# conv_pass: regrouping the outer-product units and their PSUM evacuation from two tiles to four

A Trainium2 kernel in raw Bass, reviewed for correctness before it was run.

## The reference

~~~python
import numpy as np
import jax
import jax.numpy as jnp
def _softmax(x, axis=-1):
    return jax.nn.softmax(x, axis=axis)
def _gelu(x):
    return jax.nn.gelu(x, approximate=True)
def _silu(x):
    return jax.nn.silu(x)
def _sigmoid(x):
    return jax.nn.sigmoid(x)
def _layernorm(x, axis=-1, eps=1e-05):
    m = jnp.mean(x, axis=axis, keepdims=True)
    v = jnp.var(x, axis=axis, keepdims=True)
    return (x - m) / jnp.sqrt(v + eps)
def _scatter_add(tgt, idx, src, axis=0):
    return tgt.at[idx].add(src)
def _segment_sum(src, seg, n):
    return jax.ops.segment_sum(src, seg, n)
kernel_name = 'mk_gnn_resnorm_d4_gnn_r16_f038f3'
def setup_inputs(seed: int=0):
    np.random.seed(seed)
    _w = jnp.asarray
    def _rec_inputs():
        import jax
        import jax.numpy as jnp
        _gk = jax.random.key(seed)
        x = 0.4998 + 0.2888 * jax.random.normal(jax.random.fold_in(_gk, 1), (6250, 32), jnp.float32)
        src = jax.random.randint(jax.random.fold_in(_gk, 2), (200000,), 0, 6250, jnp.int32)
        dst = jnp.minimum((6250 * jax.random.uniform(jax.random.fold_in(_gk, 3), (200000,)) ** 2.0).astype(jnp.int32), 99999)
        _o = jnp.argsort(dst, stable=True)
        src = src[_o]
        dst = dst[_o]
        edge_attr_32 = -0.00010739 + 0.99994 * jax.random.normal(jax.random.fold_in(_gk, 12), (200000, 32), jnp.float32)
        edge_weight = jax.random.uniform(jax.random.fold_in(_gk, 14), (200000,), jnp.float32, 0.0, 1)
        return (x, src, dst, edge_attr_32, edge_weight)
    x, src, dst, edge_attr_32, edge_weight = _rec_inputs()
    def _L0_gnn_setup():
        import jax, jax.numpy as jnp
        import numpy as np
        NUM_LAYERS = 3
        ALPHA = 0.9
        N_NODES = 6250
        N_CLASSES = 32
        N_EDGES = 200000
        def _gcn_norm(edge_index, edge_weight, num_nodes):
            row, col = (edge_index[0], edge_index[1])
            deg = jax.ops.segment_sum(edge_weight, col, num_segments=num_nodes)
            deg_inv_sqrt = jnp.where(deg > 0, jax.lax.rsqrt(jnp.maximum(deg, 1e-38)), 0.0)
            return deg_inv_sqrt[row] * edge_weight * deg_inv_sqrt[col]
        key = jax.random.key(seed)
        k1, k2, k3 = jax.random.split(key, 3)
        y = jax.random.uniform(k1, (N_NODES, N_CLASSES), dtype=jnp.float32)
        edge_index = jax.random.randint(k2, (2, N_EDGES), 0, N_NODES, dtype=jnp.int64)
        edge_weight = jax.random.uniform(k3, (N_EDGES,), dtype=jnp.float32)
        return {'y': y, 'edge_index': edge_index, 'edge_weight': edge_weight}
    _L0_gnn_all = _L0_gnn_setup()
    _L0_gnn_in = {k: v for k, v in _L0_gnn_all.items() if k in ()}
    del _L0_gnn_all
    def _L1_gnn_setup():
        import jax, jax.numpy as jnp
        import numpy as np
        N_NODES = 6250
        N_EDGES = 25000
        D = 32
        EH = 128
        STEPS = 6
        def _gru_cell(x, h, wih, whh, bih, bhh):
            gi = x @ wih.T + bih
            gh = h @ whh.T + bhh
            ir, iz, inn = jnp.split(gi, 3, axis=-1)
            hr, hz, hn = jnp.split(gh, 3, axis=-1)
            r = jax.nn.sigmoid(ir + hr)
            z = jax.nn.sigmoid(iz + hz)
            n = jnp.tanh(inn + r * hn)
            return (1.0 - z) * n + z * h
        key = jax.random.key(seed)
        ks = jax.random.split(key, 12)
        s = 0.05
        return {'n_feat': jax.random.normal(ks[0], (N_NODES, D), jnp.float32), 'e_feat': jax.random.normal(ks[1], (N_EDGES, D), jnp.float32), 'src': jax.random.randint(ks[2], (N_EDGES,), 0, N_NODES, jnp.int32), 'dst': jax.random.randint(ks[3], (N_EDGES,), 0, N_NODES, jnp.int32), 'lin0_w': jax.random.normal(ks[4], (D, D), jnp.float32) * s, 'lin0_b': jnp.zeros((D,), jnp.float32), 'en1_w': jax.random.normal(ks[5], (EH, D), jnp.float32) * s, 'en1_b': jnp.zeros((EH,), jnp.float32), 'en2_w': jax.random.normal(ks[6], (D * D, EH), jnp.float32) * s, 'en2_b': jnp.zeros((D * D,), jnp.float32), 'conv_bias': jnp.zeros((D,), jnp.float32), 'gru_wih': jax.random.normal(ks[7], (3 * D, D), jnp.float32) * s, 'gru_whh': jax.random.normal(ks[8], (3 * D, D), jnp.float32) * s, 'gru_bih': jnp.zeros((3 * D,), jnp.float32), 'gru_bhh': jnp.zeros((3 * D,), jnp.float32)}
    _L1_gnn_all = _L1_gnn_setup()
    _L1_gnn_in = {k: v for k, v in _L1_gnn_all.items() if k in ('lin0_w', 'lin0_b', 'en1_w', 'en1_b', 'en2_w', 'en2_b', 'conv_bias', 'gru_wih', 'gru_whh', 'gru_bih', 'gru_bhh')}
    del _L1_gnn_all
    def _L2_gnn_setup():
        import jax, jax.numpy as jnp
        import numpy as np
        N_NODES = 6250
        key = jax.random.key(seed)
        k1, k2, k3, k4 = jax.random.split(key, 4)
        features = jax.random.normal(k1, (N_NODES, 32), dtype=jnp.float32)
        src = jax.random.randint(k2, (100000,), 0, N_NODES, dtype=jnp.int64)
        dst = jax.random.randint(k3, (100000,), 0, N_NODES, dtype=jnp.int64)
        weight = jax.random.normal(k4, (32, 32), dtype=jnp.float32) * (1.0 / np.sqrt(32.0))
        bias = jnp.zeros((32,), dtype=jnp.float32)
        return {'features': features, 'src': src, 'dst': dst, 'weight': weight, 'bias': bias}
    _L2_gnn_all = _L2_gnn_setup()
    _L2_gnn_in = {k: v for k, v in _L2_gnn_all.items() if k in ('weight', 'bias')}
    del _L2_gnn_all
    def _L3_gnn_setup():
        import jax, jax.numpy as jnp
        import numpy as np
        key = jax.random.key(seed)
        k1, k2 = jax.random.split(key)
        N, E, F = (6250, 100000, 32)
        edge_index = jax.random.randint(k1, (2, E), 0, N, dtype=jnp.int64)
        input_feature = jax.random.normal(k2, (N, F), dtype=jnp.float32)
        return {'edge_index': edge_index, 'input_feature': input_feature}
    _L3_gnn_all = _L3_gnn_setup()
    _L3_gnn_in = {k: v for k, v in _L3_gnn_all.items() if k in ()}
    del _L3_gnn_all
    return {'x': x, 'src': src, 'dst': dst, 'edge_attr_32': edge_attr_32, 'edge_weight': edge_weight, 'L1_gnn_lin0_w': _L1_gnn_in['lin0_w'], 'L1_gnn_lin0_b': _L1_gnn_in['lin0_b'], 'L1_gnn_en1_w': _L1_gnn_in['en1_w'], 'L1_gnn_en1_b': _L1_gnn_in['en1_b'], 'L1_gnn_en2_w': _L1_gnn_in['en2_w'], 'L1_gnn_en2_b': _L1_gnn_in['en2_b'], 'L1_gnn_conv_bias': _L1_gnn_in['conv_bias'], 'L1_gnn_gru_wih': _L1_gnn_in['gru_wih'], 'L1_gnn_gru_whh': _L1_gnn_in['gru_whh'], 'L1_gnn_gru_bih': _L1_gnn_in['gru_bih'], 'L1_gnn_gru_bhh': _L1_gnn_in['gru_bhh'], 'L2_gnn_weight': _L2_gnn_in['weight'], 'L2_gnn_bias': _L2_gnn_in['bias']}
def reference(x, src, dst, edge_attr_32, edge_weight, L1_gnn_lin0_w, L1_gnn_lin0_b, L1_gnn_en1_w, L1_gnn_en1_b, L1_gnn_en2_w, L1_gnn_en2_b, L1_gnn_conv_bias, L1_gnn_gru_wih, L1_gnn_gru_whh, L1_gnn_gru_bih, L1_gnn_gru_bhh, L2_gnn_weight, L2_gnn_bias):
    import jax
    import jax.numpy as jnp
    def _L0_gnn_ref(y, edge_index, edge_weight):
        import jax, jax.numpy as jnp
        import numpy as np
        NUM_LAYERS = 3
        ALPHA = 0.9
        N_NODES = 6250
        N_CLASSES = 32
        N_EDGES = 200000
        def _gcn_norm(edge_index, edge_weight, num_nodes):
            row, col = (edge_index[0], edge_index[1])
            deg = jax.ops.segment_sum(edge_weight, col, num_segments=num_nodes)
            deg_inv_sqrt = jnp.where(deg > 0, jax.lax.rsqrt(jnp.maximum(deg, 1e-38)), 0.0)
            return deg_inv_sqrt[row] * edge_weight * deg_inv_sqrt[col]
        num_nodes = y.shape[0]
        row, col = (edge_index[0], edge_index[1])
        norm = _gcn_norm(edge_index, edge_weight, num_nodes)
        res = (1.0 - ALPHA) * y
        out = y
        for _ in range(NUM_LAYERS):
            msg = norm[:, None] * out[row]
            agg = jax.ops.segment_sum(msg, col, num_segments=num_nodes)
            out = jnp.clip(agg * ALPHA + res, 0.0, 1.0)
        return out
    def _L1_gnn_ref(n_feat, e_feat, src, dst, lin0_w, lin0_b, en1_w, en1_b, en2_w, en2_b, conv_bias, gru_wih, gru_whh, gru_bih, gru_bhh):
        import jax, jax.numpy as jnp
        import numpy as np
        N_NODES = 6250
        N_EDGES = 25000
        D = 32
        EH = 128
        STEPS = 6
        def _gru_cell(x, h, wih, whh, bih, bhh):
            gi = x @ wih.T + bih
            gh = h @ whh.T + bhh
            ir, iz, inn = jnp.split(gi, 3, axis=-1)
            hr, hz, hn = jnp.split(gh, 3, axis=-1)
            r = jax.nn.sigmoid(ir + hr)
            z = jax.nn.sigmoid(iz + hz)
            n = jnp.tanh(inn + r * hn)
            return (1.0 - z) * n + z * h
        n_nodes = n_feat.shape[0]
        out = jax.nn.relu(n_feat @ lin0_w.T + lin0_b)
        h = out
        eh = jax.nn.relu(e_feat @ en1_w.T + en1_b)
        w_e = (eh @ en2_w.T + en2_b).reshape(-1, D, D)
        for _ in range(STEPS):
            msg = jnp.einsum('ei,eio->eo', out[src], w_e)
            agg = jax.ops.segment_sum(msg, dst, num_segments=n_nodes) + conv_bias
            m = jax.nn.relu(agg)
            h = _gru_cell(m, h, gru_wih, gru_whh, gru_bih, gru_bhh)
            out = h
        return out
    def _L2_gnn_ref(features, src, dst, weight, bias):
        import jax, jax.numpy as jnp
        import numpy as np
        N_NODES = 6250
        n = features.shape[0]
        ones = jnp.ones(src.shape[0], dtype=features.dtype)
        deg_out = jax.ops.segment_sum(ones, src, num_segments=n)
        deg_in = jax.ops.segment_sum(ones, dst, num_segments=n)
        norm_src = jax.lax.rsqrt(jnp.maximum(deg_out, 1.0))
        norm_dst = jax.lax.rsqrt(jnp.maximum(deg_in, 1.0))
        h = features * norm_src[:, None]
        msgs = h[src]
        agg = jax.ops.segment_sum(msgs, dst, num_segments=n)
        agg = agg * norm_dst[:, None]
        out = agg @ weight + bias
        return jax.nn.relu(out)
    def _L3_gnn_ref(edge_index, input_feature):
        import jax, jax.numpy as jnp
        import numpy as np
        N = input_feature.shape[0]
        row, col = (edge_index[0], edge_index[1])
        w = jnp.where(row != col, 1.0, 0.0).astype(input_feature.dtype)
        loop = jnp.arange(N, dtype=row.dtype)
        row_f = jnp.concatenate([row, loop])
        col_f = jnp.concatenate([col, loop])
        w_f = jnp.concatenate([w, jnp.ones((N,), dtype=input_feature.dtype)])
        deg = jax.ops.segment_sum(w_f, col_f, num_segments=N)
        dis = jnp.where(deg > 0, jax.lax.rsqrt(deg), 0.0)
        ew = dis[row_f] * w_f * dis[col_f]
        out = jax.ops.segment_sum(ew[:, None] * input_feature[row_f], col_f, num_segments=N)
        return out
    edge_index = jnp.stack([src, dst])
    x = _layernorm(x + _L0_gnn_ref(x, edge_index, edge_weight), axis=-1)
    x = _layernorm(x + _L1_gnn_ref(x, edge_attr_32, src, dst, L1_gnn_lin0_w, L1_gnn_lin0_b, L1_gnn_en1_w, L1_gnn_en1_b, L1_gnn_en2_w, L1_gnn_en2_b, L1_gnn_conv_bias, L1_gnn_gru_wih, L1_gnn_gru_whh, L1_gnn_gru_bih, L1_gnn_gru_bhh), axis=-1)
    x = _layernorm(x + _L2_gnn_ref(x, src, dst, L2_gnn_weight, L2_gnn_bias), axis=-1)
    x = _layernorm(x + _L3_gnn_ref(edge_index, x), axis=-1)
    return x
_drawn_inputs = setup_inputs
def setup_inputs(seed=0):
    import zlib
    import numpy as np
    out = dict(_drawn_inputs(seed))
    spreads = {'L1_gnn_lin0_b': (0.0, 0.1),
     'L1_gnn_en1_b': (0.0, 0.1),
     'L1_gnn_en2_b': (0.0, 0.1),
     'L1_gnn_conv_bias': (0.0, 0.1),
     'L1_gnn_gru_bih': (0.0, 0.1),
     'L1_gnn_gru_bhh': (0.0, 0.1),
     'L2_gnn_bias': (0.0, 0.1)}
    factors = {}
    for name, (base, spread) in spreads.items():
        noise = np.random.default_rng([zlib.crc32(name.encode()), seed]).standard_normal(out[name].shape)
        drawn = base * np.exp(spread * noise) if base else spread * noise
        out[name] = jnp.asarray(drawn.astype(out[name].dtype))
    for name, factor in factors.items():
        out[name] = (out[name] * factor).astype(out[name].dtype)
    return out
~~~

## The kernel before

This version passed the check below.

Parts that the change does not touch are left out, as marked.

~~~python
from contextlib import ExitStack, contextmanager
import concourse.bass as bass
from concourse import mybir
from concourse.alu_op_type import AluOpType as ALU
F32 = mybir.dt.float32
BF16 = mybir.dt.bfloat16
F16 = mybir.dt.float16
I32 = mybir.dt.int32
U32 = mybir.dt.uint32
ACT = mybir.ActivationFunctionType
AX = mybir.AxisListType.X
P = 128
NODES, D, EDGES, K = 6250, 32, 200000, 128
EQ, ET = 125, 1600
NQ, NM = 98, 64
WN = 8
NC = NM // WN
NB, PW = 4, 16
HI, LO = 49, 16
NW = HI * LO
TC, L, BODIES = 16, 4, 38
TP = L * TC * BODIES
TS = TC // 2
JC, JBODIES = 8, 49
JT = L * JC * JBODIES
RING = 64
AT = TS + 1
EC, BATCHES = 8, L * BODIES
OQ, OC = 128, 19
PAD = TP - (EDGES - 1) // P - NW
GATE = 4 * D
META = 5
ROW = META + D
STEPS0, STEPS1, ALPHA, EPS = 3, 6, 0.9, 1e-5
ST, SBODIES = 16, 50
HT, HBODIES = 40, 20
RT = ET // 16
BLOCKS = NQ * NM // P
CODES, CELLS = BLOCKS * WN, BLOCKS * P
SLOTS, THIRDS, HOTS = NW // LO, 3, 4
FULL = NODES // NM
REST = NODES - FULL * NM
assert EQ * ET == EDGES and TP >= EDGES // P + NW and JT * P >= EDGES and JT % 4 == 0 and OQ * OC == TP and NW == NQ * NC and 2 * EC == TC and NB * PW == NM
@contextmanager
def phase(nc, *names):
    with ExitStack() as ctx:
        sems = [ctx.enter_context(nc.semaphore(n)) for n in names]
# ... lines 48 to 80 left out
def prepare_edges(nc, m, src, dst, weight):
    with phase(nc, "edges_in", "prep", "iotas") as (block, edges_in, prep, iotas):
# ... lines 83 to 93 left out
        def _(dve):
            do = Chain(dve, prep)
            do(nc.vector.memset(m.zeros[:, :], 0.0))
            V = nc.vector
# ... lines 98 to 192 left out
def place_windows(nc, m):
    with phase(nc, "placed", "scanned", "split_up", "numbered", "kept") as (
            block, placed, scanned, split_up, numbered, kept):
        @block.vector
        def _(dve):
            do = Chain(dve, placed)
            V = nc.vector
# ... lines 200 to 248 left out
def scatter_rows(nc, m, attr):
    attr_v = attr.rearrange("(q t) f -> q t f", t=ET)
    with phase(nc, "row_meta", "hots", "compared", "based", "added", "taken", "started", "used", "attr_a", "attr_b",
# ... lines 252 to 287 left out
        def _(dve):
            V = nc.vector
# ... lines 290 to 377 left out
def unpack_rows(nc, m):
    slots_v = m.slots.rearrange("(s t) r -> s (t r)", t=TP)
    with phase(nc, "rows_a", "rows_b", "rows_c", "rows_d", "meta_kept", "masked", "degs", "deg_sb",
# ... lines 381 to 383 left out
        def _(sp):
            with sp.Fori(0, BODIES) as i:
                for h in range(L):
                    n = i * L + h
# ... lines 388 to 393 left out
        def _(dve):
            V = nc.vector
            dve.sem_inc(meta_kept, 2 * L)
            with dve.Fori(0, BODIES) as i:
                for h in range(L):
                    n = i * L + h
# ... lines 400 to 410 left out
        def _(pe):
            pe.sem_inc(degs, L)
            with pe.Fori(0, BODIES) as i:
                for h in range(L):
                    n = i * L + h
# ... lines 416 to 424 left out
        def _(act):
            act.sem_inc(deg_sb, 2)
            for i in peeled(act, BODIES):
                for h in range(L):
                    n = i * L + h
# ... lines 430 to 434 left out
            for h in range(L):
                act.wait_ge(deg_out[h], BODIES * 16)
def close_up_sources(nc, m):
    with phase(nc, "numbers", "counted", "turned", "turned_sb", "placed", "summed", "moved", "reached", "totalled",
# ... lines 439 to 451 left out
        def _(dve):
            V = nc.vector
# ... lines 454 to 511 left out
def node_degrees(nc, m):
    with phase(nc, "deg_in", "named", "summed", "copied", "rooted", "own") as (
# ... lines 514 to 530 left out
        def _(dve):
            V = nc.vector
# ... lines 533 to 556 left out
def name_cells(nc, m):
    T = L * TC
    with phase(nc, "filled", "win_out", "win_in", "placed", "coded") as (block, filled, win_out, win_in, placed, coded):
        @block.sync
        def _(sp):
# ... lines 562 to 566 left out
            sp.wait_ge(win_out, 32)
            sp.dma_start(m.all_win[0:BODIES, 0:T],
                         m.win_dram[2 * TC:2 * TC + TP].rearrange("(i e) -> i e", e=T)).then_inc(win_in, 16)
            ends = m.win_dram.rearrange("(b e) -> b e", e=TC)[:, TC - 1:TC]
# ... lines 571 to 576 left out
        def _(dve):
            V = nc.vector
# ... lines 579 to 584 left out
            step(V.tensor_scalar(m.cell_j[:, :], m.cell_i[:, :], 7, 3, ALU.logical_shift_right, ALU.logical_shift_left))
            step(V.tensor_copy(m.cell[:, :], m.cell_j[:, :]))
            step(V.tensor_tensor(m.cell[:, :], m.cell[:, :], meta[:, :, 0], ALU.add))
            step(V.tensor_tensor(m.cell[:, :], m.cell[:, :], meta[:, :, 2], ALU.mult))
            step(V.tensor_scalar_add(code[:, :, 4], m.cell[:, :], -1.0))
            step(V.tensor_scalar(m.cell_j[:, :], m.cell_i[:, :], P - 1, None, ALU.bitwise_and))
            step(V.tensor_copy(code[:, :, 5], m.cell_j[:, :]))
            step(V.tensor_copy(m.codes[:, :], m.iota[:, 0:CODES]))
            do = Chain(dve, placed)
            dve.wait_ge(win_in, 48)
            do(V.tensor_scalar_min(m.all_win[:, :], m.all_win[:, :], float(NW - 1)))
            do(V.tensor_copy(m.all_i[:, :], m.all_win[:, :]))
            do(V.tensor_scalar(m.all_slot[:, :], m.all_i[:, :], 4, 0xffff, ALU.logical_shift_right, ALU.bitwise_and))
            do(V.tensor_copy(m.slot[:, :], m.all_slot[:, :]))
            do(V.tensor_scalar(m.all_i[:, :], m.all_i[:, :], LO - 1, 3, ALU.bitwise_and, ALU.logical_shift_left))
            do(V.tensor_copy(m.all_win[:, :], m.all_i[:, :]))
            done = m.slot[:, T:T + L]
            flush = m.flush_f.rearrange("i (g k) -> i g k", k=3)
            do(V.tensor_tensor(flush[:, :, 2], m.slot[:, T + L:T + 2 * L], done, ALU.is_gt))
            do(V.tensor_scalar_add(done, done, 1.0))
            do(V.tensor_scalar_mul(flush[:, :, 1], done, float(P)))
            do(V.tensor_scalar_mul(m.third[:, :], m.slot[:, :], 43.0))
            do(V.tensor_copy(m.all_i[:, :], m.third[:, :]))
            do(V.tensor_scalar(m.all_i[:, :], m.all_i[:, :], 7, 0xffff, ALU.logical_shift_right, ALU.bitwise_and))
            do(V.tensor_copy(m.third[:, :], m.all_i[:, :]))
            do(V.scalar_tensor_tensor(m.third[:, :], m.third[:, :], -float(THIRDS), m.slot[:, :], ALU.mult, ALU.add))
            do(V.tensor_scalar_mul(m.third[:, :], m.third[:, :], float(CELLS)))
            do(V.tensor_copy(flush[:, :, 0], m.third[:, T:T + L]))
            do(V.tensor_copy(m.flush_at[:, :], m.flush_f[:, :]))
            do(V.tensor_tensor(m.third[:, 0:T], m.third[:, 0:T], m.all_win[:, 0:T], ALU.add))
            do(V.tensor_copy(m.place_at[:, :], m.third[0:BODIES, 0:T]))
def ring_rows(nc, m, engine, i, h, q):
    first = (2 * h + q) * AT
    table = bass.at_runtime_partition(m.ring_at[0:1, first:first + AT], i)
    _, places = nc.values_load_multi_w_load_instructions(
        table, engines=[engine], min_val=0, max_val=(RING - 1) * D,
        skip_runtime_bounds_check_because="place_windows keeps every place within the ring and every block below JT // JC")
    return places
def gather_rows(nc, m, pool, got, landed, room, held):
    for b in range(JT // JC):
        if b >= RING // JC:
            pool.wait_ge(room, b - RING // JC + 1)
            hold(pool, held)
        elif b >= L:
            pool.wait_ge(landed, b - L + 1)
            hold(pool, held)
        for t in range(JC):
            row = b * JC + t
            nc.gpsimd.indirect_dma_start(
                m.xg_ring[:, row % RING * D:(row % RING + 1) * D], None, m.node_dram,
                bass.IndirectOffsetOnAxis(ap=m.src_c[:, row:row + 1], axis=0)).then_inc(got[b % L], 16)
def count_blocks(nc, m, sp, got, landed, copied, room):
    for i in peeled(sp, JBODIES):
        if not is_first(i):
            table = bass.at_runtime_partition(m.need_at[0:1, 0:L], i - 1)
            _, need = nc.values_load_multi_w_load_instructions(
                table, engines=[mybir.EngineType.SP], min_val=0, max_val=2 * L * BODIES - 1,
                skip_runtime_bounds_check_because="close_up_sources keeps every number between 0 and that of the last half batch")
        for j in range(L):
            sp.wait_ge(got[j], i * 16 * JC + 16 * JC)
            sp.sem_inc(landed, 1)
            if not is_first(i):
                sp.wait_ge(copied, (need[j] & 511) + 1)
                sp.sem_inc(room, 1)
def conv_pass(nc, m, after):
    U = TC // 2
    with phase(nc, "got_a", "got_b", "got_c", "got_d", "eh_a", "eh_b", "st_a", "st_b", "st_c", "st_d", "landed", "room",
               "copied", "masked", "twinned", "made", "summed", "g_done", "g_sb", "s_sb", "grouped", "pj_sb", "folded",
               "out_sb", "held_dve", "held_pool") as (block, *sems):
        got, eh_in, stored = sems[0:4], sems[4:6], sems[6:10]
        (landed, room, copied, masked, twinned, made, summed, g_done, g_sb, s_sb, grouped, pj_sb, folded, out_sb,
         held_dve, held_pool) = sems[10:26]
        def skewed(eng, *steps, tail=None, behind=0):
            for i in peeled(eng, BODIES, ahead=2, behind=behind):
                for h in range(L):
                    for f, lag in steps:
                        if h >= lag:
                            f(i, i * L + h - lag, h - lag)
                        elif not is_first(i):
                            f(i - 1, i * L + h - lag, h - lag + L)
            if tail is not None:
                tail()
            for late in range(max(lag for _, lag in steps)):
                for f, lag in steps:
                    if lag > late:
                        h = L + late - lag
                        f(BODIES - 1, (BODIES - 1) * L + h, h)
        @block.gpsimd
        def _(pool):
            gather_rows(nc, m, pool, got, landed, room, held_pool)
        @block.sync
        def _(sp):
            count_blocks(nc, m, sp, got, landed, copied, room)
        @block.vector
        def _(dve):
            V = nc.vector
            dve.sem_inc(made, 2 * L)
            def meta(n, word):
                return m.meta_t[:, bass.ds(n * TC * 3, TC * 3)].rearrange("s (t r) -> s t r", r=3)[:, :, word]
            def prepare(i, n, h):
                dve.wait_ge(summed, n + 1)
                dve.wait_ge(made, 2 * n + 2)
                V.tensor_tensor(m.mask[h], meta(n, 0).unsqueeze(2).broadcast_to([P, TC, WN]),
                                m.node1[:, :].unsqueeze(1).broadcast_to([P, TC, WN]),
                                ALU.is_equal).then_inc(masked, 1)
                V.tensor_tensor(m.mask_ps[h], meta(n, 0).unsqueeze(2).broadcast_to([P, TC, WN]),
                                m.node1[:, :].unsqueeze(1).broadcast_to([P, TC, WN]),
                                ALU.is_equal).then_inc(twinned, 1)
                for q in range(2):
                    places = ring_rows(nc, m, mybir.EngineType.DVE, i, h, q)
                    dve.wait_ge(landed, (places[TS] & 255) + 1)
                    hold(dve, held_dve)
                    for t in range(TS):
                        c = V.tensor_copy(m.xs[h][:, (q * TS + t) * D:(q * TS + t + 1) * D], m.xg_ring[:, bass.ds(places[t], D)])
                    c.then_inc(copied, 1)
            def spread_half(q):
                def spread(i, n, h):
                    tiles = slice(q * TS, (q + 1) * TS)
                    dve.wait_ge(twinned, n + 1)
                    dve.wait_ge(copied, 2 * n + q + 1)
                    dve.wait_ge(g_done, (n - 1 + L) * U + (q + 1) * U // 2)
                    V.tensor_tensor(
                        m.spread[q],
                        m.xs[h].rearrange("s (t i) -> s t i", i=D)[:, tiles, :].unsqueeze(3)
                        .broadcast_to([P, TS, D, WN]),
                        m.mask_ps[h][:, tiles, :].unsqueeze(2).broadcast_to([P, TS, D, WN]),
                        ALU.mult).then_inc(made, 1)
                return spread
            skewed(dve, (spread_half(0), 1), (prepare, 0), (spread_half(1), 1))
        @block.tensor
        def _(pe):
            mm = nc.tensor.matmul
            pe.sem_inc(summed, L)
            pe.sem_inc(folded, L)
            pe.sem_inc(grouped, 4)
            pe.sem_inc(g_done, L * U)
            def sum_rows(i, n, h):
                pe.wait_ge(copied, 2 * n + 2)
                pe.wait_ge(masked, n + 1)
                pe.wait_ge(s_sb, n * 4 + 1)
                for a in range(TC // 4):
                    s = mm(m.ps_s[:, a, :, :], m.xs[h][:, a * P:(a + 1) * P], m.mask[h][:, 4 * a:4 * a + 4, :],
                           start=True, stop=True)
                s.then_inc(summed, 1)
            def group(matmuls, pair):
                for x in matmuls:
                    d, j = x // 4, x % 4
                    last = mm(m.ps_pj[D * j:D * (j + 1), :], m.en2[:, x, :], m.g[pair][:, x, :, :],
                              start=(d == 0), stop=(d == D // 4 - 1))
                return last
            def outer(i, n, h):
                pe.wait_ge(eh_in[h % 2], i * 32 + h // 2 * 16 + 16)
                for u in range(U):
                    if u % (U // 2) == 0:
                        pe.wait_ge(made, 2 * n + u // (U // 2) + 1 + 2 * L)
                    pe.wait_ge(g_sb, n * U + u + 1)
                    for v in range(2):
                        t = 2 * u + v
                        o = mm(m.ps_pair[u % 4][:, v, :, :], m.eh[h % 2][:, t * K:(t + 1) * K],
                               m.spread[t // TS][:, t % TS, :, :], start=True, stop=True)
                    o.then_inc(g_done, 1)
                    if is_first(i) and h < 2:
                        continue
                    if u == U // 2 - 1:
                        if h % 2 == 0:
                            pe.wait_ge(g_sb, n * U + 4)
                            pe.wait_ge(pj_sb, n + 2)
                        first = (h % 2) * D // 2
                        last = group(range(first, first + D // 2), 1 - h // 2)
                        if h % 2 == 1:
                            last.then_inc(grouped, 2)
            def last_group():
                pe.wait_ge(g_sb, BODIES * L * U + 4)
                pe.wait_ge(pj_sb, BODIES * L + 2)
                group(range(D), 1).then_inc(grouped, 2)
            def fold(i, n, h):
                pe.wait_ge(s_sb, n * 4 + 5)
                pe.wait_ge(pj_sb, n - h % 2 + 6)
                pe.wait_ge(out_sb, n + 1)
                mm(m.ps_out, m.pj[h // 2][:, (h % 2) * P:(h % 2 + 1) * P], m.fold, start=True, stop=False)
                mm(m.ps_out, m.s[h], after, start=False, stop=True).then_inc(folded, 1)
            skewed(pe, (fold, 4), (sum_rows, 0), (outer, 0), tail=last_group)
        @block.scalar
        def _(act):
            copy = ACT.Copy
            act.sem_inc(s_sb, 1)
            act.sem_inc(out_sb, 1)
            act.sem_inc(g_sb, 4)
            act.sem_inc(pj_sb, 4)
            def copy_sums(i, n, h):
                act.wait_ge(summed, n + 1 + L)
                act.wait_ge(folded, n + 1)
                for j in range(4):
                    rows = slice(D * j, D * (j + 1))
                    nc.scalar.activation(m.s_diag[h][rows, :, j, :],
                                         m.ps_s[rows, :, j, :], copy).then_inc(s_sb, 1)
            def fetch_eh(n, h):
                act.dma_start(m.eh[h % 2], m.eh_dram[:, bass.ds(n * TC * K, TC * K)]).then_inc(eh_in[h % 2], 16)
            def copy_outer(i, n, h):
                for u in range(U):
                    act.wait_ge(g_done, (n + L) * U + u + 1)
                    t = (h % 2) * TC + 2 * u
                    nc.scalar.activation(m.g[h // 2][:, :, t:t + 2, :],
                                         m.ps_pair[u % 4].rearrange("k t i n -> k i t n"), copy).then_inc(g_sb, 1)
                if not (is_last(i, BODIES) and h >= L - 2):
                    act.wait_ge(g_done, (n + L) * U + U)
                    fetch_eh(n + 2, h)
            def copy_groups(i, n, h):
                if h % 2 == 0:
                    return
                act.wait_ge(grouped, n + 5)
                act.wait_ge(folded, n - 3 + L)
                nc.scalar.activation(m.pj[h // 2], m.ps_pj, copy).then_inc(pj_sb, 2)
            def store(i, n, h):
                act.wait_ge(folded, n + 1 + L)
                wait_after_first(act, stored[h], i * 16)
                nc.scalar.activation(m.part[h], m.ps_out, copy).then_inc(out_sb, 1)
                act.wait_ge(out_sb, n + 2)
                act.dma_start(m.part_dram[bass.ds(n * TC * WN, TC * WN), :], m.part[h]).then_inc(stored[h], 16)
            for h in range(2):
                fetch_eh(h, h)
            skewed(act, (store, 4), (copy_sums, 0), (copy_outer, 0), (copy_groups, 2), behind=1)
            for h in range(L):
                act.wait_ge(stored[h], BODIES * 16)
def plain_pass(nc, m, weight, after, encode=None):
    per = 2 if weight is not None else 1
    with phase(nc, "got_a", "got_b", "got_c", "got_d", "st_a", "st_b", "st_c", "st_d", "landed", "room", "copied", "masked",
               "summed", "s_sb", "folded", "out_sb", "held_act", "held_pool", "attr_a", "attr_b", "eh_a", "eh_b", "unpacked",
               "turned", "turned_sb", "encoded", "biased", "relu") as (block, *sems):
        got, stored, (landed, room, copied, masked, summed, s_sb, folded, out_sb, held_act, held_pool) = (
            sems[0:4], sems[4:8], sems[8:18])
        attr_in, eh_out, (unpacked, turned, turned_sb, encoded, biased, relu) = sems[18:20], sems[20:22], sems[22:28]
        slots_v = m.slots.rearrange("(s t) r -> s (t r)", t=TP)
        def skewed(eng, *steps):
            for i in peeled(eng, BODIES, ahead=2):
                for h in range(L):
                    for f, lag in steps:
                        if h >= lag:
                            f(i, i * L + h - lag, h - lag)
                        elif not is_first(i):
                            f(i - 1, i * L + h - lag, h - lag + L)
            for late in range(max(lag for _, lag in steps)):
                for f, lag in steps:
                    if lag > late:
                        h = L + late - lag
                        f(BODIES - 1, (BODIES - 1) * L + h, h)
        @block.gpsimd
        def _(pool):
            gather_rows(nc, m, pool, got, landed, room, held_pool)
        @block.sync
        def _(sp):
            count_blocks(nc, m, sp, got, landed, copied, room)
        @block.scalar
        def _(act):
            def copy_rows(i, n, h):
                for q in range(2):
                    places = ring_rows(nc, m, mybir.EngineType.Activation, i, h, q)
                    if q == 0:
                        act.wait_ge(summed, n + 1)
                        hold(act, held_act)
                    act.wait_ge(landed, (places[TS] & 255) + 1)
                    hold(act, held_act)
                    for t in range(TS):
                        c = nc.scalar.activation(m.xs[h][:, (q * TS + t) * D:(q * TS + t + 1) * D],
                                                 m.xg_ring[:, bass.ds(places[t], D)], ACT.Copy)
                    c.then_inc(copied, 1)
            def store(i, n, h):
                act.wait_ge(out_sb, n + 2)
                hold(act, held_act)
# ... lines 854 to 859 left out
            def store_eh(i, n, h):
                act.wait_ge(relu, n + 2)
                hold(act, held_act)
                act.dma_start(m.eh_dram[:, bass.ds(n * EC * K + encode * BATCHES * EC * K, EC * K)],
                              m.eh[h % 2][:, 0:EC * K]).then_inc(eh_out[h % 2], 16)
            if encode is not None:
                skewed(act, (fetch_attr, 0), (copy_rows, 0), (store, 4), (store_eh, 4))
                for h in range(2):
                    act.wait_ge(eh_out[h], BODIES * 32)
            else:
                skewed(act, (copy_rows, 0), (store, 4))
            for h in range(L):
                act.wait_ge(stored[h], BODIES * 16)
        @block.vector
        def _(dve):
            V = nc.vector
# ... lines 876 to 907 left out
            def rectify(i, n, h):
# ... lines 909 to 911 left out
                else:
                    wait_after_first(dve, eh_out[h % 2], i * 32)
                out = m.eh[h % 2][:, 0:EC * K]
                V.tensor_tensor(out.rearrange("s (g x) -> s g x", g=2), m.ps_eh[h % 2],
                                m.en1_b[:, :].unsqueeze(1).broadcast_to([P, 2, 4 * K]), ALU.add).then_inc(biased, 1)
# ... lines 917 to 961 left out
def adjacency_pass(nc, m):
    with phase(nc, "win_in", "kept", "cleared") as (block, win_in, kept, cleared):
# ... lines 964 to 968 left out
        def _(dve):
            V = nc.vector
# ... lines 971 to 976 left out
    with phase(nc, "got_a", "got_b", "got_c", "got_d", "st_a", "st_b", "st_c", "st_d", "landed", "room", "copied", "masked",
# ... lines 978 to 982 left out
        def skewed(eng, *steps):
            for i in peeled(eng, BODIES, ahead=2):
                for h in range(L):
                    for f, lag in steps:
# ... lines 987 to 990 left out
            for late in range(max(lag for _, lag in steps)):
                for f, lag in steps:
                    if lag > late:
                        h = L + late - lag
                        f(BODIES - 1, (BODIES - 1) * L + h, h)
        @block.gpsimd
        def _(pool):
# ... lines 998 to 1002 left out
        def _(act):
# ... lines 1004 to 1040 left out
            skewed(act, (copy_and_flush, 0), (copy_sums, 1), (copy_out, 2))
            flush(BODIES, BATCHES, 0)
            act.wait_ge(flushed[1], 8 * BATCHES)
            act.dma_start(m.cells_dram[0:P, :], m.cells[:, 0:CELLS]).then_inc(flushed[1], 16)
            act.wait_ge(flushed[0], 8 * BATCHES)
            act.wait_ge(flushed[1], 8 * BATCHES + 16)
            for h in range(L):
                act.wait_ge(stored[h], BODIES * 16)
        @block.vector
        def _(dve):
            V = nc.vector
# ... lines 1052 to 1202 left out
def layer_norm(nc, m, do, to_act, from_act, x, y):
    V = nc.vector
# ... lines 1205 to 1222 left out
def load_everything(nc, m, x, w):
# ... lines 1224 to 1258 left out
    with phase(nc, "own") as (block, own):
        @block.vector
        def _(dve):
            do = Chain(dve, own)
            V = nc.vector
# ... lines 1264 to 1266 left out
def propagate(nc, m):
# ... lines 1268 to 1277 left out
    def step(encode):
# ... lines 1279 to 1283 left out
        with phase(nc, "ready", "stored", "own") as (block, ready, stored, own):
            @block.vector
            def _(dve):
                V = nc.vector
# ... lines 1288 to 1355 left out
def gru(nc, m):
    gates = m.gates.rearrange("q (m g) -> q m g", g=GATE)
    part = lambda j: gates[:, :, j * D:(j + 1) * D]
    with phase(nc, "biased", "relu", "turned", "turned_sb", "gate_ps", "gate_sb", "sig", "pre_n", "tanh",
# ... lines 1360 to 1362 left out
        def _(dve):
            V = nc.vector
# ... lines 1365 to 1431 left out
                sp.dma_start(m.own_dram.rearrange("(q m) f -> q (m f)", m=NM), m.h).then_inc(own_stored, 16)
                sp.wait_ge(own_stored, 16)
def graph_conv(nc, m):
    scale_and_store(nc, m, m.inv_out, m.own_edges)
    dense_pass(nc, m, m.own_dram, m.w2)
    with phase(nc, "own") as (block, own):
        @block.vector
        def _(dve):
            V = nc.vector
            do = Chain(dve, own)
            for c in range(NB):
                do(V.tensor_tensor(feats(m.h[:, c * PW * D:(c + 1) * PW * D]), feats(m.agg[c]),
                                   by_node(m.inv_in[:, c * PW:(c + 1) * PW], PW), ALU.mult))
            do(V.tensor_tensor(feats(m.h), feats(m.h), by_feature(m.b2), ALU.add))
            do(V.tensor_scalar_max(m.h, m.h, 0.0))
    norm_phase(nc, m)
def self_loop_conv(nc, m):
    scale_and_store(nc, m, m.inv_self)
    dense_pass(nc, m, m.node_dram, m.fold)
    with phase(nc, "own") as (block, own):
        @block.vector
        def _(dve):
            V = nc.vector
            do = Chain(dve, own)
            for c in range(NB):
                do(V.tensor_tensor(feats(m.h[:, c * PW * D:(c + 1) * PW * D]), feats(m.agg[c]),
                                   by_node(m.inv_self[:, c * PW:(c + 1) * PW], PW), ALU.mult))
    norm_phase(nc, m)
def store_result(nc, m, out):
    with phase(nc, "stored") as (block, stored):
        @block.sync
        def _(sp):
            sp.dma_start(out[0:FULL * NM, :].rearrange("(q m) f -> q (m f)", m=NM),
                         m.x[0:FULL, :]).then_inc(stored, 16)
            sp.dma_start(out[FULL * NM:NODES, :].rearrange("(q m) f -> q (m f)", q=1),
                         m.x[FULL:FULL + 1, 0:REST * D]).then_inc(stored, 16)
            sp.wait_ge(stored, 32)
def build(nc, x, src, dst, attr, weight, w, out):
    m = Mem()
    with ExitStack() as whole:
        def make(stack):
            def sb(name, shape, dt=F32, halves=0):
                if halves:
                    return [stack.enter_context(nc.sbuf_tensor(f"sb_{name}{i}", shape, dt))[:] for i in range(halves)]
                return stack.enter_context(nc.sbuf_tensor(f"sb_{name}", shape, dt))[:]
            return sb
        sb = make(whole)
        dram = lambda name, shape, dt=F32: nc.dram_tensor(name, shape, dt, kind="Internal").ap()
        m.slots = dram("slots", [P * TP, ROW])
        m.eh_dram = dram("eh", [P, TP * K])
        m.node_dram = dram("node_rows", [NQ * NM, D])
        m.part_dram = dram("parts", [TP * WN, D])
        m.deg_dram = dram("degree_parts", [3, TP * WN])
        m.row_dram = dram("window_counts", [NW])
        m.win_rows, m.whi_rows = dram("window_rows", [ET * EQ], F16), dram("window_digits", [ET * EQ], F16)
        m.ring_of_dram, m.block_of_dram = (dram(n, [TP], I32) for n in ("ring_places", "row_blocks"))
        m.need_dram = dram("tiles_needed", [JT // JC], I32)
        m.win_dram = dram("tile_windows", [TC * (BATCHES + 2 * L)])
        m.cells_dram = dram("adjacency", [(SLOTS + 1) * P, CELLS])
        m.own_dram = dram("own_rows", [NQ * NM, D])
        psum = lambda name, n: whole.enter_context(nc.psum_tensor(name, [P, n, 512], F32))[:]
        banks4, banks_s, banks_p = psum("banks4", 4), psum("banks_s", 2), psum("banks_p", 2)
        m.ps_g = banks4
        m.agg = [banks4[0:NQ, c, :] for c in range(NB)]
        m.agg_of = [banks4[0:NQ, c // 2, (c % 2) * WN * D:(c % 2 + 1) * WN * D] for c in range(NC)]
        m.ps_pair = [banks4[:, b, :].rearrange("k (t i n) -> k t i n", t=2, n=WN) for b in range(4)]
        m.ps_s = banks_s[:, 0, 0:TC * WN].rearrange("p (a j n) -> p a j n", j=4, n=WN)
        m.ps_out = banks_s[:, 1, 0:D]
        m.ps_s2 = [banks_s[:, h, :] for h in range(2)]
        m.ps_pj = banks_p[:, 0, 0:2 * TC * WN]
        m.mask_ps = [banks_p[:, 1, h * TC * WN:(h + 1) * TC * WN].rearrange("p (t n) -> p t n", n=WN) for h in range(L)]
        m.ps_p2 = [banks_p[0:NQ, h, :] for h in range(2)]
        m.ps_count = banks_s[0:HI, 0, 0:ST * LO]
        m.ps_src = banks_s[0:NQ, 1, 0:NM]
        m.ps_base = [banks4[0:EQ, b, 0:ST * LO] for b in range(2)]
        m.ps_start = banks4[0:HI, 2, 0:ST * LO]
        m.ps_turn = banks_p[:, 0, 0:EC * D]
        m.ps_deg = [banks4[0:3, b, 0:TC * WN] for b in range(2)]
        m.ps_eh = [banks4[:, 2 * b:2 * b + 2, :] for b in range(2)]
        m.ps_need = banks_p[0:1, 0, 0:JT // JC]
        m.ps_cells = [banks4[:, b, 0:CODES].rearrange("p (s x) -> p s x", x=WN) for b in range(HOTS)]
        m.ps_dense = [banks_s[:, h, 0:P] for h in range(2)]
        m.ps_degree = banks4[0:NQ, 1, 0:NC * 3 * WN]
        m.iota, m.win_of = sb("iota", [P, NW]), sb("win_of", [OQ, OC])
        m.row_of = sb("row_of", [OQ, OC])
        m.ring_at, m.need_at = sb("ring_at", [BODIES, 2 * L * AT], I32), sb("need_at", [JBODIES, L], I32)
        m.ident = sb("ident", [P, P])
        m.node1, m.fold = sb("node1", [P, WN]), sb("fold", [P, D])
        m.deg_out = sb("deg_out", [NQ, NM])
        m.deg_w, m.positive, m.inv_w, m.inv_self, m.inv_in, m.inv_out, m.own_edges, m.stat = (
            sb(n, [NQ, NM]) for n in ("deg_w", "positive", "inv_w", "inv_self", "inv_in", "inv_out", "own_edges", "stat"))
        m.place_at, m.flush_at = sb("place_at", [BODIES, L * TC], I32), sb("flush_at", [BODIES + 1, 3 * L], I32)
        m.codes = sb("codes", [P, CODES], F16)
        with ExitStack() as setup:
            sb = make(setup)
            m.win, m.whi, m.wlo, m.shi, m.slo = (sb(n, [EQ, ET]) for n in ("win", "whi", "wlo", "shi", "slo"))
            m.meta = sb("meta", [EQ, ET * META])
            m.pcol = sb("pcol", [P, 1])
            m.before = sb("before", [P, P])
            m.zero_b = sb("zero_b", [1, P], BF16)
            m.count, m.starts, m.total = sb("count", [HI, ST * LO]), sb("starts", [HI, ST * LO]), sb("total", [HI, LO])
            m.zeros = sb("zeros", [P, OQ * ROW])
            with ExitStack() as stage:
                sb = make(stage)
                m.src, m.dst, m.tmp_i, m.key_i = (sb(n, [EQ, ET], I32) for n in ("src", "dst", "tmp_i", "key_i"))
                m.wcol = sb("wcol", [EQ, ET])
                m.iota_i, m.pcol_i = sb("iota_i", [P, NW], I32), sb("pcol_i", [P, 1], I32)
                prepare_edges(nc, m, src, dst, weight)
            with ExitStack() as stage:
                sb = make(stage)
                m.cnt, m.tiles, m.scan0, m.scan1, m.first, m.first_slot = (
                    sb(n, [P, NW]) for n in ("cnt", "tiles", "scan0", "scan1", "first", "first_slot"))
                m.cnt_i = sb("cnt_i", [P, NW], I32)
                m.tnum, m.begun = sb("tnum", [P, 1]), sb("begun", [OQ, 1])
                m.row_of_i, m.ring_of_i, m.block_of_i = (sb(n, [OQ, OC], I32) for n in ("row_of_i", "ring_of_i", "block_of_i"))
                m.hot_hi = sb("hot_hi", [EQ, HT, HI], BF16, halves=2)
                m.hot_lo = sb("hot_lo", [EQ, HT, LO], BF16, halves=2)
                m.rows_t = sb("rows_t", [RT, 8, 4 * EQ], F16)
                count_windows(nc, m)
                place_windows(nc, m)
            with ExitStack() as stage:
                sb = make(stage)
                m.start_sb = sb("start_sb", [HI, ST * LO], halves=2)
                m.win_row = sb("win_row", [EQ, ST * EQ], F16, halves=2)
                m.whi_row = sb("whi_row", [HI, ST * EQ], F16, halves=2)
                m.hot_t = sb("hot_t", [HI, ST * EQ], halves=2)
                m.same = sb("same", [EQ, ST * EQ], BF16, halves=2)
                m.ahead, m.win_now = sb("ahead", [EQ, ST], halves=2), sb("win_now", [EQ, ST], halves=2)
                m.picked = sb("picked", [EQ, ST, LO], halves=2)
                m.now_hi = sb("now_hi", [EQ, ST, HI], BF16, halves=2)
                m.now_lo = sb("now_lo", [EQ, ST, LO], BF16, halves=2)
# ... lines 1563 to 1571 left out
        m.mask = sb("mask", [P, TC, WN], halves=L)
        eh = sb("eh_sb", [P, 2, TC * K])
        m.eh = [eh[:, h] for h in range(2)]
        m.en1, m.en1_b = sb("en1", [P, 4 * K]), sb("en1_b", [P, 4 * K])
        m.x, m.h, m.y = (sb(n, [NQ, NM * D]) for n in ("x_sb", "h_sb", "y_sb"))
# ... lines 1577 to 1582 left out
        with ExitStack() as encode:
# ... lines 1584 to 1594 left out
            m.filling = sb("filling", [TC, BATCHES + 2 * L])
            m.all_win, m.slot, m.third = (sb(n, [BODIES + 1, L * TC + 2 * L]) for n in ("all_win", "slot", "third"))
            m.all_i, m.all_slot = (sb(n, [BODIES + 1, L * TC + 2 * L], I32) for n in ("all_i", "all_slot"))
            m.flush_f = sb("flush_f", [BODIES + 1, 3 * L])
            unpack_rows(nc, m)
            close_up_sources(nc, m)
# ... lines 1601 to 1609 left out
        m.cells, m.win_row = work[:, 0:THIRDS * CELLS + P], work[:, 0:TP]
        m.keep = eh.rearrange("p h x -> p (h x)")[:, 0:TP]
        m.hot_row, m.hot_code = sb("hot_row", [P, P], BF16, halves=HOTS), sb("hot_code", [P, CODES], BF16, halves=HOTS)
        m.code = sb("code", [P, 2 * TC], halves=2)
        m.slot_cells = [work[:, h * CELLS:(h + 1) * CELLS] for h in range(2)]
        m.turned = work[:, 2 * CELLS:3 * CELLS]
        m.x_rows, m.own_rows = (eh[:, h, 0:BLOCKS * D] for h in range(2))
        m.own_now = sb("own_now", [P, D], halves=2)
        m.spread, m.g = [spread[:, h] for h in range(2)], [g[:, h] for h in range(2)]
# ... lines 1619 to 1641 left out
def kernel(x, src, dst, edge_attr_32, edge_weight, L1_gnn_lin0_w, L1_gnn_lin0_b, L1_gnn_en1_w, L1_gnn_en1_b,
# ... lines 1643 to 1649 left out
    def put(name, a):
        arrays[name] = np.ascontiguousarray(a)
        return nc.dram_tensor(name, arrays[name].shape, mybir.dt.from_np(arrays[name].dtype), kind="ExternalInput").ap()
# ... lines 1653 to 1663 left out
    out = nc.dram_tensor("out", (NODES, D), F32, kind="ExternalOutput").ap()
# ... lines 1665 to 1667 left out
~~~

## The change

The pass now handles four edge tiles per outer-product unit instead of two, so the Scalar engine evacuates 1024 PSUM values with one copy rather than 512. The four banks of `banks4` become two double-bank buffers, `m.ps_four`, used in alternation. The unit count `U` falls from 8 to 4, and the semaphore seeds and waits are rescaled to two buffers. The aim is to halve the number of evacuation instructions and their fixed cost while keeping the arithmetic the same.

~~~diff
--- before.py
+++ after.py
@@ -646,9 +646,9 @@
             if not is_first(i):
                 sp.wait_ge(copied, (need[j] & 511) + 1)
                 sp.sem_inc(room, 1)
 def conv_pass(nc, m, after):
-    U = TC // 2
+    U = TC // 4
     with phase(nc, "got_a", "got_b", "got_c", "got_d", "eh_a", "eh_b", "st_a", "st_b", "st_c", "st_d", "landed", "room",
                "copied", "masked", "twinned", "made", "summed", "g_done", "g_sb", "s_sb", "grouped", "pj_sb", "folded",
                "out_sb", "held_dve", "held_pool") as (block, *sems):
         got, eh_in, stored = sems[0:4], sems[4:6], sems[6:10]
@@ -737,25 +737,25 @@
                 for u in range(U):
                     if u % (U // 2) == 0:
                         pe.wait_ge(made, 2 * n + u // (U // 2) + 1 + 2 * L)
                     pe.wait_ge(g_sb, n * U + u + 1)
-                    for v in range(2):
-                        t = 2 * u + v
-                        o = mm(m.ps_pair[u % 4][:, v, :, :], m.eh[h % 2][:, t * K:(t + 1) * K],
+                    for v in range(4):
+                        t = 4 * u + v
+                        o = mm(m.ps_four[u % 2][:, v, :, :], m.eh[h % 2][:, t * K:(t + 1) * K],
                                m.spread[t // TS][:, t % TS, :, :], start=True, stop=True)
                     o.then_inc(g_done, 1)
                     if is_first(i) and h < 2:
                         continue
                     if u == U // 2 - 1:
                         if h % 2 == 0:
-                            pe.wait_ge(g_sb, n * U + 4)
+                            pe.wait_ge(g_sb, n * U + 2)
                             pe.wait_ge(pj_sb, n + 2)
                         first = (h % 2) * D // 2
                         last = group(range(first, first + D // 2), 1 - h // 2)
                         if h % 2 == 1:
                             last.then_inc(grouped, 2)
             def last_group():
-                pe.wait_ge(g_sb, BODIES * L * U + 4)
+                pe.wait_ge(g_sb, BODIES * L * U + 2)
                 pe.wait_ge(pj_sb, BODIES * L + 2)
                 group(range(D), 1).then_inc(grouped, 2)
             def fold(i, n, h):
                 pe.wait_ge(s_sb, n * 4 + 5)
@@ -768,9 +768,9 @@
         def _(act):
             copy = ACT.Copy
             act.sem_inc(s_sb, 1)
             act.sem_inc(out_sb, 1)
-            act.sem_inc(g_sb, 4)
+            act.sem_inc(g_sb, 2)
             act.sem_inc(pj_sb, 4)
             def copy_sums(i, n, h):
                 act.wait_ge(summed, n + 1 + L)
                 act.wait_ge(folded, n + 1)
@@ -782,11 +782,11 @@
                 act.dma_start(m.eh[h % 2], m.eh_dram[:, bass.ds(n * TC * K, TC * K)]).then_inc(eh_in[h % 2], 16)
             def copy_outer(i, n, h):
                 for u in range(U):
                     act.wait_ge(g_done, (n + L) * U + u + 1)
-                    t = (h % 2) * TC + 2 * u
-                    nc.scalar.activation(m.g[h // 2][:, :, t:t + 2, :],
-                                         m.ps_pair[u % 4].rearrange("k t i n -> k i t n"), copy).then_inc(g_sb, 1)
+                    t = (h % 2) * TC + 4 * u
+                    nc.scalar.activation(m.g[h // 2][:, :, t:t + 4, :],
+                                         m.ps_four[u % 2].rearrange("k t i n -> k i t n"), copy).then_inc(g_sb, 1)
                 if not (is_last(i, BODIES) and h >= L - 2):
                     act.wait_ge(g_done, (n + L) * U + U)
                     fetch_eh(n + 2, h)
             def copy_groups(i, n, h):
@@ -1493,9 +1493,9 @@
         banks4, banks_s, banks_p = psum("banks4", 4), psum("banks_s", 2), psum("banks_p", 2)
         m.ps_g = banks4
         m.agg = [banks4[0:NQ, c, :] for c in range(NB)]
         m.agg_of = [banks4[0:NQ, c // 2, (c % 2) * WN * D:(c % 2 + 1) * WN * D] for c in range(NC)]
-        m.ps_pair = [banks4[:, b, :].rearrange("k (t i n) -> k t i n", t=2, n=WN) for b in range(4)]
+        m.ps_four = [banks4[:, 2 * b:2 * b + 2, :].rearrange("k b (t i n) -> k (b t) i n", t=2, n=WN) for b in range(2)]
         m.ps_s = banks_s[:, 0, 0:TC * WN].rearrange("p (a j n) -> p a j n", j=4, n=WN)
         m.ps_out = banks_s[:, 1, 0:D]
         m.ps_s2 = [banks_s[:, h, :] for h in range(2)]
         m.ps_pj = banks_p[:, 0, 0:2 * TC * WN]
~~~

## The check

The check is the build for the chip, then a run in the instruction-level simulator with its race detector on. The run must end, and the outputs must be finite and agree with the reference within bounds. The ways it can end:

A. it passes
B. a data race: two accesses to the same memory (SBUF, PSUM or DRAM) that nothing orders, a PSUM bank conflict among them
C. a semaphore race: a wait that different increments can meet, or an increment or clear that is not ordered with a wait and can change what the wait sees
D. deadlock or hang: instructions wait on each other for ever, whether the build finds the cycle, the simulator stops, or the run times out
E. NaN or inf turns up in an output or on the way
F. wrong values: finite, but they differ from the reference by more than the check allows
G. a read of memory that was never written or still holds another tile's data, or an access out of bounds
H. the build refuses the kernel: no space, an operand or instruction that the hardware rules do not allow, or a check of the builder such as low-precision accumulation
I. the chip stops the program with an error

## The review, before the run

**PSUM buffers.** `m.ps_four[b]` views banks 2b and 2b+1 as `k (b t) i n`. The strides are 512 for b and 256 for the inner t, so `(b t)` is one dimension of four at stride 256. `m.slots.rearrange("(s t) r -> s (t r)", t=TP)` already splits and merges in one expression. Each matmul writes `[:, v, :, :]`, which is 256 contiguous fp32. v=0,1 fill the first bank and v=2,3 the second, so no output crosses a bank. Every matmul has `start=True, stop=True`; clearing a neighbour's written-bits in the same bank does no harm, since nothing accumulates there. All 1024 columns are written before they are read.

**PE against ACT on those banks.** Let k = n·4+u. PE waits `g_sb >= n * U + u + 1` with seed 2, so at least k−1 copies are done. That includes unit k−2, the last user of buffer u%2. U is even, so u%2 equals k%2 across batches. ACT waits `g_done >= (n + L) * U + u + 1` with seed L·U = 16, so it reads only after unit k's fourth matmul. PE and ACT therefore use different bank pairs, and no bank collision arises.

**The wide ACT copy.** The input is [128, 32, 4, 8] at strides 8, 256, 1. The output `m.g[h // 2][:, :, t:t + 4, :]` has the same shape. The rank is the same as before, with only one count changed. The Trainium skill's advanced engine page says one instruction may read several PSUM banks on this chip, and `rectify` already reads the two-bank `m.ps_eh` on the Vector engine. The offset t = (h%2)·16+4u runs over 0..28, so all 32 tiles of a pair are filled.

**`m.spread` reuse.** Half q holds eight tiles. With t = 4u+v, t//TS equals u//2, so half 0 serves u=0,1 and half 1 serves u=2,3. The `made` wait falls at u=0 and u=2. DVE waits `(n - 1 + L) * U + (q + 1) * U // 2`, where the added term is 2 or 4: up to the last unit that reads that half. For n=0 the targets are 14 and 16, which the seed meets.

**`m.g` and the groups.** The group is issued at u==1 and waits `g_sb >= n * U + 2`, so 4n copies are done: every copy through batch n−1. A later write to the same pair follows a `g_done` from a unit issued after the group on PE. `last_group` waits 152·4+2 = 610, which is the seed plus all 608 copies. The `grouped` and `pj_sb` counts are per batch and do not depend on U.

**`m.eh` reuse.** `fetch_eh(n + 2, h)` still follows `(n + L) * U + U`, the last unit of batch n. The `eh_in` counts are unchanged.

**Deadlock.** Having fewer buffers makes unit (n,1) need copy (n−1,3), where it previously had more slack. Those copies need only PE work up to outer(n−1), plus `store(n-5)` and `copy_sums(n-1)`, which also lead backwards. `copy_groups(n-3)` needs `grouped` from outer(n−1) at u==1, already issued before outer(n), and `folded` from an older fold. Unit (n,2) needs copy (n,0). Ahead of it on ACT, `copy_sums(n)` needs only `sum_rows(n)` and `fold(n-4)`, both before `outer(n)` on PE. `spread_half(1)` of n follows `prepare` of n+1 on DVE, but that waits for sums of n−3 and spreads of n−3. No cycle appears.

**Semaphore use.** `g_sb` rises only on ACT and `g_done` only on PE, each in program order. The totals are lower than before.

**Numerics.** Operands, dtypes and accumulation order are unchanged, so the values should be identical.

**Remaining doubt.** The least certain place is the two-bank `m.ps_four` view as a Scalar-engine source, together with any use of the old `m.ps_pair` in code not shown. All uses visible are converted.

A 93%, B 2%, C 1%, D 1%, E 0.3%, F 1%, G 0.4%, H 1%, I 0.3%.

Forecast: A

## The result

The version passed the check. It also gave the right result on a Trainium2 chip.

## Which parts matter

Each of these was run through the same check:

- the change without its part at lines 750 to 750 (from `pe.wait_ge(g_sb, n * U + 4)`) of the kernel before: passed the check
- the change without its part at lines 757 to 757 (from `pe.wait_ge(g_sb, BODIES * L * U + 4)`) of the kernel before: deadlocked ("DeadlockException: Deadlock detected! / simulate(): machine quiescent with 5 timeline(s) still parked — deadlock: /   core 0 I-38339: parked on SemWait { wait: SyncWait { sync_type: semaphore, id: 151, ant_name: Some("g_sb"), wait_mode: sem_ge_imm, wait_value: Some(612), wait_reg: None }, receive_overhead_ns: 12 }")
- the change without its part at lines 772 to 772 (from `act.sem_inc(g_sb, 4)`) of the kernel before: failed with a data race ("PsumBankConflict: PSUM bank conflict (core 0): PE WRITE(banks4) and the earlier Activation READ(banks4) both use PSUM bank 0, partitions 0-31, and nothing orders them: the earlier instruction is Activation instruction #9721 and engine PE is only synchronized with Activation instructions through #9714. Two engines may not access one 2048-byte PSUM bank within the same 32-partition quadrant at the same time, reads included and whether or not their bytes overlap (here partitions 0-127 on Activation and 0-127 on PE): the bank is one single-ported RAM per par")

## Why

**Bank pairs between PE and ACT.** Number the units k = n·4 + u. Unit k writes `m.ps_four[u % 2]`, whose previous reader is copy k−2. PE waits `pe.wait_ge(g_sb, n * U + u + 1)`, and `act.sem_inc(g_sb, 2)` seeds two. The wait therefore admits unit k only after k−1 copies, counted from the start, and copy k−2 is the last of these.

The run that kept `act.sem_inc(g_sb, 4)` confirms this. With seed 4 the same wait asks for only k−3 copies, two short. The check stopped on a PE write to bank 0 against an earlier Activation read, with PE "only synchronized with Activation instructions through #9714" while the read was #9721. Four was the right seed for four single-bank buffers; two double-bank buffers need two.

**The other direction.** ACT reads unit k after `act.wait_ge(g_done, (n + L) * U + u + 1)`. The seed `L * U` is 16, so k+1 units must be finished. The increment hangs on the matmul with v = 3, the last of the unit's four, and matmuls complete in program order.

**The end of the pass.** `last_group` waits `BODIES * L * U + 2` = 38·4·4 + 2 = 610. The seed gives 2 and the copies give 608, so the total is exactly 610.

With the old `+ 4` the target is 612, the printed wait value, and the run deadlocked. ACT's last `copy_outer` ends only after the last `outer` has issued its matmuls, and it makes the last `g_sb` increment. ACT then runs `copy_groups` for batch 149 and reaches `store` for batch 148, which waits for that batch's fold. On PE, `last_group` is the tail and stands before that fold. So PE waits for an increment nothing will make, and ACT waits for a fold behind PE. PE's wait is in the message; ACT's place is counted from the code.

**The group wait in the loop.** `pe.wait_ge(g_sb, n * U + 2)` demands 4n copies, that is, all of batch n−1. At u = 1 the unit's own wait already asks for `n * U + 2`, so this line adds nothing. The run that kept `+ 4` passed: it asks for 4n+2 copies, and the extra two are copies of units 0 and 1 of batch n, which PE has issued by then. The larger value is only stricter. Removing the line was not run.

**`m.spread`.** A half holds eight tiles. With t = 4u + v, `t // TS` is 0 for u = 0, 1 and 1 for u = 2, 3. The `made` wait falls at u = 0 and u = 2. DVE's `(n - 1 + L) * U + (q + 1) * U // 2` releases a half after two or four units. Both waits scale through `U`. Leaving them on a fixed 8 would have broken them (not run).

**`m.g`.** The slice `t:t + 4` with t = (h%2)·16 + 4u fills all 32 tiles of a pair. A pair is overwritten only after a `g_done` from a unit that PE issues after the group that read it.

**The two-bank view.** Strides 512 and 256 merge to four tiles at 256. Each matmul writes 256 contiguous values inside one bank. The build and the chip run accept the wide Scalar read.

**Not settled.** No timing is shown, so the gain is unknown. The view, the tile index and `U` itself were not left out one at a time; they rest on the full pass and on counting.

## On a chip

The simulator's pass alone would leave open whether the chip reads the two-bank source correctly and whether the real overlap of PE and ACT stays free of bank collisions; the Trainium skill's PSUM page says such a collision raises an error and mostly gives wrong data for reads. The reported Trainium2 run gave the right result, which supports both points for that run. Nothing shown speaks to speed on the chip.

## The review in hindsight

The forecast was right, and the deciding step was the count of buffer reuse: "PE waits `g_sb >= n * U + u + 1` with seed 2, so at least k−1 copies are done. That includes unit k−2". The run with the old seed failed with a bank conflict on such a pair, a PE write of `banks4` against an earlier Activation read. The second decisive count, "152·4+2 = 610, which is the seed plus all 608 copies", is what the run with `+ 4` bears out by hanging on 612.

One point was left unexamined without harm. The review named the in-loop group wait as what puts the copies before the group's reads of `m.g`. At u = 1 the unit wait just above it already asks for `n * U + 2`, so the three `g_sb` constants that changed from 4 to 2 were not equally important. The passing run with line 750 kept agrees with this.

The doubt about the two-bank source was reasonable to keep. What spoke for that source was the visible `rectify`, which reads `m.ps_eh` over two banks on the Vector engine, and the skill's statement on multi-bank reads.

## What to carry to other kernels

When the number of buffers in a ring changes, recompute the seed of the free-buffer semaphore from the new count: here a seed left at the old, larger count let PE write banks that ACT could still be reading. Recompute also every wait that includes the seed, above all the final one, where a target above seed plus total increments hangs at the end of the pass. A wait in mid-loop that is too high by a little may only be stricter, so work out for each constant whether the increments it asks for are already on their way.
